# A change to a kernel

A Trainium2 kernel in Tile. Each change is traced through the code before it is run; then its result is given, and at the end why.

## The inputs

From the reference program:

~~~python
kernel_name = 'mk_adaln_d1_jaxref_r4_e0b12a'
_drawn_inputs = setup_inputs
def setup_inputs(seed: int=0):
    np.random.seed(seed)
    _w = jnp.asarray
    def _L0_attn_setup():
        import jax, jax.numpy as jnp
        import numpy as np
        key = jax.random.key(seed)
        k1, k2, k3 = jax.random.split(key, 3)
        N, S, D = (8, 512, 256)
        x = jax.random.normal(k1, (N, S, D), dtype=jnp.float32)
        std = np.sqrt(2.0 / D).astype(np.float32)
        w_lhs = jax.random.normal(k2, (1, 1, D), dtype=jnp.float32) * std
        w_rhs = jax.random.normal(k3, (1, 1, D), dtype=jnp.float32) * std
        return {'x': x, 'w_lhs': w_lhs, 'w_rhs': w_rhs}
    _L0_attn_in = _L0_attn_setup()
    def _L0_ffn_setup():
        import jax, jax.numpy as jnp
        import numpy as np
        HIDDEN = 256
        INTER = 1024
        key = jax.random.key(seed)
        k1, k2, k3, k4, k5 = jax.random.split(key, 5)
        hidden_states = jax.random.normal(k1, (4, 512, HIDDEN), dtype=jnp.float32)
        W1 = jax.random.normal(k2, (HIDDEN, INTER), dtype=jnp.float32) * (1.0 / np.sqrt(HIDDEN))
        b1 = jax.random.normal(k3, (INTER,), dtype=jnp.float32) * 0.02
        W2 = jax.random.normal(k4, (INTER, HIDDEN), dtype=jnp.float32) * (1.0 / np.sqrt(INTER))
        b2 = jax.random.normal(k5, (HIDDEN,), dtype=jnp.float32) * 0.02
        return {'hidden_states': hidden_states, 'W1': W1, 'b1': b1, 'W2': W2, 'b2': b2}
    _L0_ffn_in = _L0_ffn_setup()
    _L0_c = _w((lambda *s: np.random.randn(*s).astype(np.float32) * 0.05)(8, 256))
    _L0_wmod = _w((lambda *s: np.random.randn(*s).astype(np.float32) * 0.05)(256, 6 * 256) * 256 ** (-0.5))
    _d = {'L0_attn_x': _L0_attn_in['x'], 'L0_attn_w_lhs': _L0_attn_in['w_lhs'], 'L0_attn_w_rhs': _L0_attn_in['w_rhs'], 'L0_ffn_W1': _L0_ffn_in['W1'], 'L0_ffn_b1': _L0_ffn_in['b1'], 'L0_ffn_W2': _L0_ffn_in['W2'], 'L0_ffn_b2': _L0_ffn_in['b2'], 'L0_c': _L0_c, 'L0_wmod': _L0_wmod}
    _x0 = _d['L0_attn_x']
    _d['L0_attn_x'] = jax.random.normal(jax.random.fold_in(jax.random.key(seed), 1), (8, 1024, 256), dtype=_x0.dtype)
    del _x0
    return _d
def setup_inputs(seed=0):
    import zlib
    import numpy as np
    out = dict(_drawn_inputs(seed))
    spreads = {}
    factors = {'L0_attn_w_lhs': 8.0, 'L0_attn_w_rhs': 8.0, 'L0_ffn_b1': 8.0, 'L0_ffn_b2': 8.0}
    for name, (base, spread) in spreads.items():
        noise = np.random.default_rng([zlib.crc32(name.encode()), seed]).standard_normal(out[name].shape)
        drawn = base * np.exp(spread * noise) if base else spread * noise
        out[name] = jnp.asarray(drawn.astype(out[name].dtype))
    for name, factor in factors.items():
        out[name] = (out[name] * factor).astype(out[name].dtype)
    return out
~~~

## The kernel

This version passes the check below.

~~~python
from contextlib import ExitStack
import concourse.bass as bass
import concourse.tile as tile
from concourse import bass_isa, mybir
from concourse.bass import ds, ts
from concourse.masks import make_identity
from concourse._compat import with_exitstack
F32 = mybir.dt.float32
F32R = mybir.dt.float32r
AF = mybir.ActivationFunctionType
ALU = mybir.AluOpType
PSUM = bass.MemoryType.PSUM
P = 128
EPS = 1e-5
GATE_MIN = 0.25
@with_exitstack
def adaln_block_kernel(
    ctx: ExitStack,
    tc: tile.TileContext,
    x: bass.AP,
    w_lhs: bass.AP,
    w_rhs: bass.AP,
    W1: bass.AP,
    b1: bass.AP,
    W2: bass.AP,
    b2: bass.AP,
    c: bass.AP,
    wmod: bass.AP,
    out: bass.AP,
):
    nc = tc.nc
    B, S, D = x.shape
    INTER = W1.shape[1]
    ND = D // P
    NI = INTER // P
    H = 512
    NH = S // H
    TH = H // P
    NT = S // P
    G = B * NH
    HW = D + 2
    const = ctx.enter_context(tc.tile_pool(name="const", bufs=1))
    sb = ctx.enter_context(tc.tile_pool(name="sb", bufs=2))
    ps = ctx.enter_context(tc.tile_pool(name="ps", bufs=2, space=PSUM))
    dram = ctx.enter_context(tc.tile_pool(name="dram", bufs=1, space=bass.MemoryType.DRAM))
    def bank(tag, name, bufs):
        return ps.tile([P, H], F32, tag=tag, name=name, bufs=bufs)
    def acc_bank(name):
        return bank("acc", name, 4)
    def tr_bank(name):
        return bank("tr", name, 2)
    def s_tile(name):
        return sb.tile([P, H], F32, tag="s", name=name, bufs=12)
    def row_tile(name):
        return sb.tile([P, D], F32, tag="row", name=name, bufs=4)
    c_sb = row_tile("c_sb")[:B]
    nc.sync.dma_start(out=c_sb, in_=c)
    NV = NI + 2 * ND
    vecs = const.tile([NV, P], F32, name="vecs")
    nc.scalar.dma_start(out=vecs[0:NI, :], in_=b1.rearrange("(k p) -> k p", p=P))
    nc.scalar.dma_start(
        out=vecs[NI : NI + ND, :], in_=w_lhs.rearrange("a b (k p) -> (a b k) p", p=P)
    )
    nc.scalar.dma_start(
        out=vecs[NI + ND : NV, :], in_=w_rhs.rearrange("a b (k p) -> (a b k) p", p=P)
    )
    wm = {}
    def load_wm(n, eng):
        for k in range(ND):
            wm[k, n] = s_tile(f"wm_{k}_{n}")
            eng.dma_start(out=wm[k, n], in_=wmod[ts(k, P), ts(n, H)])
    load_wm(0, nc.sync)
    xl_t = {}
    def load_x(b, g):
        t = sb.tile([P, TH, D], F32, tag="xl", name=f"xl_{b}_{g}", bufs=4)
        nc.sync.dma_start(
            out=t, in_=x[b, ds(g * H, H), :].rearrange("(t p) d -> p t d", p=P)
        )
        xl_t[b, g] = t
    load_x(0, 0)
    load_x(0, 1)
    load_wm(1, nc.scalar)
    load_wm(2, nc.scalar)
    b2_sb = row_tile("b2_sb")[:B]
    nc.scalar.dma_start(out=b2_sb, in_=b2.partition_broadcast(B))
    ident = const.tile([P, P], F32, name="ident")
    make_identity(nc, ident)
    neghalf = const.tile([P, TH], F32, name="neghalf")
    nc.gpsimd.memset(neghalf, -0.5)
    den = row_tile("den")[:B]
    nc.scalar.activation(den, c_sb, AF.Exp, scale=-1.0)
    nc.vector.tensor_scalar(den, den, 1.0, None, ALU.add)
    nc.vector.reciprocal(den, den)
    nc.vector.tensor_tensor(den, c_sb, den, ALU.mult)
    pt = tr_bank("pt_c")
    for k in range(ND):
        nc.tensor.transpose(pt[:, ts(k, B)], den[:, ts(k, P)], ident[:B, :B])
    nc.tensor.transpose(pt[:, ds(ND * B, NV)], vecs, ident[:NV, :NV])
    scT = const.tile([P, ND, B], F32, name="scT")
    nc.vector.tensor_copy(scT.rearrange("p k b -> p (k b)"), pt[:, : ND * B])
    cols = const.tile([P, NV], F32, name="cols")
    nc.vector.tensor_copy(cols, pt[:, ds(ND * B, NV)])
    b1_col = lambda i: cols[:, i : i + 1]
    wl_col = lambda k: cols[:, NI + k : NI + k + 1]
    wr_col = lambda k: cols[:, NI + ND + k : NI + ND + k + 1]
    colmod = const.tile([P, 2 * 2 * ND, B], F32, name="colmod")
    def mod_cols(which):
        pc = tr_bank(f"pmc_{which}")
        for j in range(2):
            for k2 in range(ND):
                at = (3 * which + j) * D + k2 * P
                for k in range(ND):
                    nc.tensor.matmul(
                        pc[:, ts(j * ND + k2, B)],
                        lhsT=wm[k, at // H][:, ds(at % H, P)],
                        rhs=scT[:, k, :],
                        start=(k == 0),
                        stop=(k == ND - 1),
                    )
        v = lambda j: colmod[:, ds((2 * which + j) * ND, ND), :].rearrange("p k b -> p (k b)")
        nc.vector.tensor_copy(v(0), pc[:, : ND * B])
        nc.vector.tensor_scalar(v(1), pc[:, ds(ND * B, ND * B)], 1.0, None, ALU.add)
    def shift_col(which, k, b):
        return colmod[:, 2 * which * ND + k, b : b + 1]
    def scale_col(which, k, b):
        return colmod[:, (2 * which + 1) * ND + k, b : b + 1]
    rows_d = dram.tile([4, B, D], F32, name="rows_d")
    mod_t = {}
    def mod_rows(s0, n):
        pm = acc_bank(f"pm_{s0}")[:B, : n * D]
        at = s0 * D
        for k in range(ND):
            nc.tensor.matmul(
                pm, lhsT=scT[:, k, :], rhs=wm[k, at // H][:, ds(at % H, n * D)],
                start=(k == 0), stop=(k == ND - 1),
            )
        m = s_tile(f"mod_{s0}")[:B, : n * D]
        nc.scalar.copy(m, pm)
        for j in range(n):
            mod_t[s0 + j] = m[:, ts(j, D)]
    def gate(s):
        v = mod_t[s]
        sign = row_tile(f"sign_{s}")[:B]
        nc.vector.tensor_scalar(sign, v, 0.0, 2.0, ALU.is_ge, ALU.mult)
        nc.vector.tensor_scalar(sign, sign, -1.0, None, ALU.add)
        nc.vector.scalar_tensor_tensor(v, v, -1.0, v, ALU.mult, ALU.max)
        nc.vector.scalar_tensor_tensor(v, v, GATE_MIN, sign, ALU.max, ALU.mult)
    def store_rows():
        sa, ca, ga, gb = (mod_t[s] for s in (0, 1, 2, 5))
        gate(2)
        nc.gpsimd.tensor_scalar(ca, ca, 1.0, None, ALU.add)
        nc.gpsimd.tensor_tensor(ca, ca, ga, ALU.mult)
        nc.sync.dma_start(out=rows_d[0], in_=ca)
        nc.gpsimd.tensor_tensor(sa, sa, ga, ALU.mult)
        nc.sync.dma_start(out=rows_d[1], in_=sa)
        gate(5)
        nc.sync.dma_start(out=rows_d[2], in_=gb)
        nc.gpsimd.tensor_tensor(b2_sb, b2_sb, gb, ALU.mult)
        nc.sync.dma_start(out=rows_d[3], in_=b2_sb)
    rows_t = {}
    GATE_A, SHIFT_A, GATE_B, BIAS_B = range(4)
    def load_rows(b):
        for s in range(4):
            t = sb.tile([P, D], F32, tag=f"r{s}", name=f"r{s}_{b}", bufs=2)
            nc.sync.dma_start(out=t, in_=rows_d[s, b : b + 1].partition_broadcast(P))
            rows_t[b, s] = t
    w1h = const.tile([P, ND, INTER], F32R, name="w1h")
    w1l = const.tile([P, ND, INTER], F32R, name="w1l")
    w2h = const.tile([P, NI, D], F32R, name="w2h")
    w2l = const.tile([P, NI, D], F32R, name="w2l")
    def split(hi, lo, src, eng):
        if eng is nc.scalar:
            nc.scalar.copy(hi, src)
        else:
            nc.vector.tensor_copy(hi, src)
        nc.vector.tensor_tensor(lo, src, hi.bitcast(F32), ALU.subtract)
    def stage(name):
        return sb.tile([P, H], F32, tag="pl", name=name, bufs=NT)
    def load_w1(k, j):
        t = stage(f"w1s_{k}_{j}")
        nc.sync.dma_start(out=t, in_=W1[ts(k, P), ts(j, H)])
        split(w1h[:, k, ts(j, H)], w1l[:, k, ts(j, H)], t, nc.scalar)
    def load_w2(j):
        t = stage(f"w2s_{j}")
        nc.sync.dma_start(
            out=t.rearrange("p (i d) -> p i d", d=D),
            in_=W2[ds(j * 2 * P, 2 * P), :].rearrange("(i p) d -> p i d", p=P),
        )
        sl = lambda w: w[:, ts(j, 2), :].rearrange("p i d -> p (i d)")
        split(sl(w2h), sl(w2l), t, nc.scalar)
    def norm_stats(mv, src, name):
        st = sb.tile([P, nc.vector.BN_STATS_DIM], F32, tag="st", name=f"st_{name}", bufs=4)
        nc.vector.bn_stats(st, src)
        nc.vector.bn_aggr(mv, st)
    def rstd_of(r, var, n):
        nc.vector.tensor_scalar(r, var, EPS, None, ALU.add)
        nc.gpsimd.tensor_tensor(r, r, neghalf[:, :n], ALU.pow)
    hh = [const.tile([P, HW], F32R, name=f"hh_{t}") for t in range(NT)]
    hl = [const.tile([P, D], F32R, name=f"hl_{t}") for t in range(NT)]
    for t in range(NT):
        nc.gpsimd.memset(hh[t][:, D:HW].bitcast(F32), 1.0)
    T_t, st_t = {}, {}
    def ln1_stats(b, g):
        xl = xl_t[b, g]
        mv = sb.tile([P, TH, 2], F32, tag="mva", name=f"mva_{b}_{g}")
        r = sb.tile([P, TH], F32, tag="ra", name=f"ra_{b}_{g}")
        for t in range(TH):
            norm_stats(mv[:, t, :], xl[:, t, :], f"a{b}_{g}_{t}")
        rstd_of(r, mv[:, :, 1], TH)
        st_t[b, g] = (mv, r)
    def ln1_apply(b, g, t):
        mv, r = st_t[b, g]
        v = xl_t[b, g][:, t, :]
        nc.vector.tensor_scalar(
            v, v, mv[:, t, 0:1], r[:, t : t + 1], ALU.subtract, ALU.mult
        )
    def transpose_h(b, g, k):
        h = xl_t[b, g]
        if k == 0:
            for n in ("lh", "ll", "rh", "rl"):
                T_t[n, b, g] = sb.tile(
                    [P, ND, H], F32R, tag=f"{n}{g}", name=f"{n}_{b}_{g}", bufs=1
                )
        pt = tr_bank(f"pth_{b}_{g}_{k}")
        for t in range(TH):
            nc.tensor.transpose(pt[:, ts(t, P)], h[:, t, ts(k, P)], ident)
        nc.scalar.activation(
            pt, pt, AF.Identity, bias=shift_col(0, k, b), scale=scale_col(0, k, b)
        )
        for n, w in (("l", wl_col(k)), ("r", wr_col(k))):
            nc.scalar.activation(T_t[n + "h", b, g][:, k, :], pt, AF.Copy, scale=w)
        T_t[b, g, k] = pt
    def transpose_h_low(b, g, k):
        pt = T_t[b, g, k]
        for n, w in (("l", wl_col(k)), ("r", wr_col(k))):
            hi, lo = T_t[n + "h", b, g][:, k, :], T_t[n + "l", b, g][:, k, :]
            nc.vector.scalar_tensor_tensor(
                lo, pt, w, hi.bitcast(F32), ALU.mult, ALU.subtract
            )
    def split_h(b, t):
        src = xl_t[b, t // TH][:, t % TH, :]
        split(hh[t][:, :D], hl[t], src, nc.scalar)
    S_t, M_t = {}, {}
    def put(b, g, j, c0, src):
        n = src.shape[1]
        if (b, g, j) not in S_t:
            S_t[b, g, j] = s_tile(f"s_{b}_{g}_{j}")
        nc.scalar.copy(S_t[b, g, j][:, ds(c0, n)], src)
        if (b, g) not in M_t:
            M_t[b, g] = sb.tile([P, H], F32, tag="m", name=f"m_{b}_{g}", bufs=2)
            assert n == H
            nc.vector.tensor_copy(M_t[b, g], src)
        else:
            m = M_t[b, g][:, ds(c0, n)]
            nc.vector.tensor_tensor(m, src, m, ALU.max)
    def score_rows(b, gt, i, gs, c0):
        pa = acc_bank(f"ps_{b}_{gt}_{i}_{gs}")
        o = pa[:, c0:H]
        n = 0
        for k in range(ND):
            for wn, mn in (("rh", "lh"), ("rh", "ll"), ("rl", "lh")):
                nc.tensor.matmul(
                    o,
                    lhsT=T_t[wn, b, gt][:, k, ts(i, P)],
                    rhs=T_t[mn, b, gs][:, k, c0:H],
                    start=(n == 0),
                    stop=(n == 3 * ND - 1),
                )
                n += 1
        return o
    def mirror(bank_of, name, src, c0, n, dst):
        pt = bank_of(f"{name}_{c0}")
        for q in range(n):
            nc.tensor.transpose(pt[:, ts(q, P)], S_t[src[q]][:, ts(c0, P)], ident)
        put(*dst, 0, pt[:, : n * P])
    def scores(b, g):
        base = g * TH
        def direct(gt, i, c0):
            put(b, g, gt * TH + i, c0, score_rows(b, gt, i, g, c0))
        D_ = [lambda i=i: direct(g, i, min(i, TH - 2) * P) for i in range(TH)]
        diag = [(b, g, base + q) for q in range(TH)]
        M_ = [
            lambda i=i: mirror(
                tr_bank, f"pts_{b}_{g}", diag, i, min(i, TH - 2), (b, g, base + i)
            )
            for i in range(1, TH)
        ]
        if g == 1:
            return D_, M_, [], []
        E_ = [lambda i=i: direct(1, i, 0) for i in range(TH)]
        below = [(b, 0, TH + q) for q in range(TH)]
        Z_ = [
            lambda i=i: mirror(acc_bank, f"ptq_{b}", below, i, TH, (b, 1, i))
            for i in range(TH)
        ]
        return D_, M_, E_, Z_
    def column_max(b, g):
        mb = sb.tile([P, H], F32, tag="mb", name=f"mb_{b}_{g}", bufs=1)
        nc.gpsimd.partition_all_reduce(mb, M_t[b, g], P, bass_isa.ReduceOp.max)
        M_t[b, g, "all"] = mb
    P_t = {}
    def shift(b, g, j, eng=nc.gpsimd):
        s = S_t[b, g, j]
        eng.tensor_tensor(s, s, M_t[b, g, "all"], ALU.subtract)
    def expo(b, g, j):
        e = acc_bank(f"e_{b}_{g}_{j}")
        nc.scalar.activation(e, S_t[b, g, j], AF.Exp)
        ph = sb.tile([P, H], F32R, tag="ph", name=f"ph_{b}_{g}_{j}", bufs=NT)
        pl = sb.tile([P, H], F32R, tag="pl", name=f"pl_{b}_{g}_{j}", bufs=NT)
        split(ph, pl, e, nc.scalar)
        P_t[b, g, j] = (ph, pl)
    x2_t, xr_t, h2_t = {}, {}, {}
    def load_xr(b, g, i):
        t = sb.tile([P, D], F32, tag="xr", name=f"xr_{b}_{g}_{i}", bufs=4)
        nc.sync.dma_start(out=t, in_=x[b, ds((g * TH + i) * P, P), :])
        xr_t[b, g, i] = t
    def shift_x(b, g, i):
        t = xr_t[b, g, i]
        nc.gpsimd.tensor_tensor(t, t, rows_t[b, SHIFT_A], ALU.add)
    def attend_part(b, g, i, j):
        ph, pl = P_t[b, g, j]
        for n, (w, m, wd) in enumerate(((ph, hh, HW), (ph, hl, D), (pl, hh, HW))):
            nc.tensor.matmul(
                x2_t[b, g, i, "o"][:, :wd],
                lhsT=w[:, ts(i, P)],
                rhs=m[j][:, :wd],
                start=(j == 0 and n == 0),
                stop=(j == NT - 1 and n == 2),
            )
    def attend(b, g, i):
        x2_t[b, g, i, "o"] = acc_bank(f"po_{b}_{g}_{i}")
        for j in range(NT):
            attend_part(b, g, i, j)
    def residual(b, g, i):
        po = x2_t[b, g, i, "o"]
        x2 = sb.tile([P, D], F32, tag="x2", name=f"x2_{b}_{g}_{i}", bufs=9)
        mv = sb.tile([P, 2], F32, tag="mvb", name=f"mvb_{b}_{g}_{i}", bufs=4)
        r = sb.tile([P, 1], F32, tag="rb", name=f"rb_{b}_{g}_{i}", bufs=4)
        x2_t[b, g, i] = x2
        st_t[b, g, i] = (mv, r)
        rl = sb.tile([P, 1], F32, tag="rl", name=f"rl_{b}_{g}_{i}", bufs=4)
        nc.vector.reciprocal(rl, po[:, D : D + 1])
        nc.vector.scalar_tensor_tensor(
            x2, po[:, :D], rl, rows_t[b, GATE_A], ALU.mult, ALU.mult
        )
        nc.vector.tensor_tensor(x2, x2, xr_t[b, g, i], ALU.add)
        norm_stats(mv, x2, f"b{b}_{g}_{i}")
        rstd_of(r, mv[:, 1:2], 1)
    def ln2_apply(b, g, i):
        mv, r = st_t[b, g, i]
        xn = row_tile(f"xn_{b}_{g}_{i}")
        st_t[b, g, i, "x"] = xn
        nc.vector.tensor_scalar(
            xn, x2_t[b, g, i], mv[:, 0:1], r, ALU.subtract, ALU.mult
        )
    def ln2_transpose(b, g, i):
        if i == 0:
            h2_t[b, g] = tuple(
                sb.tile([P, ND, H], F32R, tag=f"h2{n}", name=f"h2{n}_{b}_{g}", bufs=1)
                for n in "hl"
            )
        xn = st_t[b, g, i, "x"]
        pt = tr_bank(f"ptx_{b}_{g}_{i}")[:, :D]
        for k in range(ND):
            nc.tensor.transpose(pt[:, ts(k, P)], xn[:, ts(k, P)], ident)
        for k in range(ND):
            v = pt[:, ts(k, P)]
            nc.scalar.activation(
                v, v, AF.Identity, bias=shift_col(1, k, b), scale=scale_col(1, k, b)
            )
        hi, lo = (h2[:, :, ts(i, P)] for h2 in h2_t[b, g])
        src = pt.rearrange("p (k s) -> p k s", k=ND)
        nc.scalar.copy(hi, src)
        h2_t[b, g, i] = lambda: nc.vector.tensor_tensor(lo, src, hi.bitcast(F32), ALU.subtract)
    def bias_x2(b, g, i):
        x2 = x2_t[b, g, i]
        nc.gpsimd.tensor_tensor(x2, x2, rows_t[b, BIAS_B], ALU.add)
    f_t, y_t = {}, {}
    def up(b, g, i):
        hi, lo = h2_t[b, g]
        pf = acc_bank(f"pf_{b}_{g}_{i}")
        n = 0
        for k in range(ND):
            for w, m in ((w1h, hi), (w1h, lo), (w1l, hi)):
                nc.tensor.matmul(
                    pf, lhsT=w[:, k, ts(i, P)], rhs=m[:, k, :],
                    start=(n == 0), stop=(n == 3 * ND - 1),
                )
                n += 1
        fh = sb.tile([P, H], F32R, tag="fh", name=f"fh_{b}_{g}_{i}", bufs=3)
        fl = sb.tile([P, H], F32R, tag="fl", name=f"fl_{b}_{g}_{i}", bufs=3)
        f_t[b, g, i] = (fh, fl)
        return pf
    def activate(b, g, i, pf):
        fh, fl = f_t[b, g, i]
        nc.scalar.activation(pf, pf, AF.Relu, bias=b1_col(i))
        split(fh, fl, pf, nc.scalar)
    def down(b, g, i, tiles=range(TH)):
        if (b, g) not in y_t:
            y_t[b, g] = [bank("y", f"py_{b}_{g}_{t}", 2) for t in range(TH // 2)]
        fh, fl = f_t[b, g, i]
        for t in tiles:
            for n, (w, m) in enumerate(((fh, w2h), (fh, w2l), (fl, w2h))):
                nc.tensor.matmul(
                    y_t[b, g][t // 2][:, ts(t % 2, D)],
                    lhsT=w[:, ts(t, P)],
                    rhs=m[:, i, :],
                    start=(i == 0 and n == 0 and t % 2 == 0),
                    stop=(i == NI - 1 and n == 2),
                    skip_group_check=True,
                )
    fin_t = {}
    def finish_gate(b, g, t):
        y = row_tile(f"y_{b}_{g}_{t}")
        fin_t[b, g, t] = y
        nc.vector.tensor_tensor(
            y, y_t[b, g][t // 2][:, ts(t % 2, D)], rows_t[b, GATE_B], ALU.mult
        )
    def finish_add(b, g, t, eng=nc.gpsimd):
        x2 = x2_t[b, g, t]
        eng.tensor_tensor(x2, x2, fin_t[b, g, t], ALU.add)
        nc.sync.dma_start(out=out[b, ds((g * TH + t) * P, P), :], in_=x2)
    LAG = 2
    KEEP = 2
    EXPS = {1: (0,), 2: (1,), 3: (2, 3), 4: (4,), 5: (5,), 6: (6,), 7: (7,)}
    def score_phase(two, ln, kept):
        D_, M_, E_, Z_ = scores(*two) if two else ([], [], [], [])
        T_ = lambda i: ln2_transpose(*ln, i)
        L_ = lambda i: h2_t[(*ln, i)]()
        K_ = [lambda i=i, t=t: down(*kept, i, (t,)) for i in range(NI - KEEP, NI) for t in range(TH)]
        K_ = K_ if kept else []
        if not two:
            ln2_apply(*ln, TH - 1)
            seq = K_[:2] + [lambda: T_(TH - 2)] + K_[2:] + [lambda: T_(TH - 1)]
            for f in seq:
                f()
            L_(TH - 2)
            L_(TH - 1)
            return
        D_[0]()
        ln2_apply(*ln, TH - 1)
        D_[1]()
        T_(TH - 2)
        D_[2]()
        L_(TH - 2)
        D_[3]()
        fill = E_ if E_ else [lambda n=n: [f() for f in K_[n : n + 1]] for n in range(4)]
        fill[0]()
        for i in range(3):
            M_[i]()
            fill[i + 1]()
        column_max(*two)
        T_(TH - 1)
        L_(TH - 1)
        for f in Z_:
            f()
        for f in K_ if E_ else K_[4:]:
            f()
    mod_cols(0)
    mod_rows(0, 2)
    mod_rows(2, 1)
    mod_rows(5, 1)
    mod_cols(1)
    store_rows()
    load_rows(0)
    for g in range(NH):
        ln1_stats(0, g)
        for t in range(TH):
            ln1_apply(0, g, t)
        for k in range(ND):
            transpose_h(0, g, k)
            transpose_h_low(0, g, k)
    for i in range(TH):
        load_xr(0, 0, i)
    D_, M_, E_, Z_ = scores(0, 0)
    for f in D_ + E_[:1]:
        f()
    for f, e in zip(M_, E_[1:]):
        f()
        e()
    column_max(0, 0)
    for f in Z_:
        f()
    load_x(1, 0)
    load_x(1, 1)
    for t in range(NT):
        split_h(0, t)
    for k in range(ND):
        for j in range(INTER // H):
            load_w1(k, j)
    for j in range(NI // 2):
        load_w2(j)
    for i in range(TH):
        x2_t[0, 0, i, "o"] = acc_bank(f"po_0_0_{i}") if i < 2 else bank("y", f"po_0_0_{i}", 2)
    for j in range(NT):
        shift(0, 0, j, nc.vector if j % 3 == 0 else nc.gpsimd)
        expo(0, 0, j)
        for i in range(TH):
            attend_part(0, 0, i, j)
    for i in range(TH):
        shift_x(0, 0, i)
        residual(0, 0, i)
        if i:
            ln2_apply(0, 0, i - 1)
        if i >= 2:
            ln2_transpose(0, 0, i - 2)
            h2_t[0, 0, i - 2]()
    score_phase((0, 1), (0, 0), None)
    for g in range(NH):
        ln1_stats(1, g)
        for t in range(TH):
            ln1_apply(1, g, t)
    prev = None
    for q in range(G):
        cur = divmod(q, NH)
        nxt = divmod(q + 1, NH) if q + 1 < G else None
        two = divmod(q + 2, NH) if q + 2 < G else None
        nb = cur[0] + 1
        first = cur[1] == 0 and nb < B
        second = cur[1] == NH - 1 and nb < B
        if second:
            load_rows(nb)
            if nb + 1 < B:
                load_x(nb + 1, 0)
                load_x(nb + 1, 1)
        if nxt:
            for i in range(TH):
                load_xr(*nxt, i)
            for j in range(NT):
                shift(*nxt, j)
            for i in range(TH):
                shift_x(*nxt, i)
        for i in range(NI):
            pf = up(*cur, i)
            if prev and i < 2:
                for t in range(2 * i, 2 * i + 2):
                    finish_gate(*prev, t)
            activate(*cur, i, pf)
            if nxt:
                for j in EXPS.get(i, ()):
                    expo(*nxt, j)
            if first and i in (3, 5):
                transpose_h(nb, 0, (i - 3) // 2)
                transpose_h_low(nb, 0, (i - 3) // 2)
            if second:
                split_h(nb, i)
                if nb + 1 < B:
                    if i in (2, 5):
                        ln1_stats(nb + 1, (i - 2) // 3)
                    if i in (3, 4, 6, 7):
                        for t in range(2):
                            ln1_apply(nb + 1, i // 6, (i - 3) % 3 * 2 + t)
            if prev and i == 2:
                for t in range(TH):
                    finish_add(*prev, t)
            if LAG <= i < NI + LAG - KEEP:
                down(*cur, i - LAG)
        for i in range(NI - LAG, NI - KEEP):
            down(*cur, i)
        if nxt:
            for i in range(TH):
                attend(*nxt, i)
                if first and i < ND:
                    transpose_h(nb, 1, i)
                if i >= 2:
                    ln2_transpose(*nxt, i - 2)
                residual(*nxt, i)
                if i:
                    ln2_apply(*nxt, i - 1)
                if first and i < ND:
                    transpose_h_low(nb, 1, i)
                if i >= 2:
                    h2_t[(*nxt, i - 2)]()
                bias_x2(*cur, i)
            score_phase(two, nxt, cur)
        else:
            for i in range(NI - KEEP, NI):
                down(*cur, i)
        prev = cur
    for t in range(TH):
        bias_x2(*prev, t)
    for t in range(TH):
        finish_gate(*prev, t)
        finish_add(*prev, t, nc.vector)
_INS = [
    "L0_attn_x",
    "L0_attn_w_lhs",
    "L0_attn_w_rhs",
    "L0_ffn_W1",
    "L0_ffn_b1",
    "L0_ffn_W2",
    "L0_ffn_b2",
    "L0_c",
    "L0_wmod",
]
def kernel(**inputs):
    import numpy as _np
    import concourse.bacc as _bacc
    import concourse.tile as _tile
    from concourse import mybir as _mybir
    from concourse.bass_utils import run_bass_kernel_spmd as _run
    nc = _bacc.Bacc("TRN2", target_bir_lowering=False, num_devices=1)
    arrays, args = {}, []
    for name in _INS:
        a = _np.ascontiguousarray(inputs[name])
        arrays[f"in_{name}_dram"] = a
        args.append(
            nc.dram_tensor(
                f"in_{name}_dram", a.shape, _mybir.dt.from_np(a.dtype), kind="ExternalInput"
            ).ap()
        )
    shape = tuple(inputs["L0_attn_x"].shape)
    args.append(nc.dram_tensor("out_0_dram", shape, F32, kind="ExternalOutput").ap())
    E = _mybir.EngineType
    with _tile.TileContext(nc) as tc:
        with tc.manual_schedule(engines={E.PE, E.Activation, E.DVE, E.Pool}):
            adaln_block_kernel(tc, *args)
    r = _run(nc, [arrays], core_ids=[0])
    return r.results[0]["out_0_dram"]
~~~

## The check

Each version is built for the chip and then run in the instruction-level simulator with its race detector on. The run must end, and the outputs must be finite and agree with the reference within bounds. A version can fail by a data race, a semaphore race, a deadlock, NaN or inf, wrong values, a read of memory that it has not written, or a refusal by the build. The simulator fills memory that was never written with NaN and refuses most reads of bytes that still belong to an earlier tile. Tile gives a tile its slot at its first write; tiles of one tag take their slots in the order in which the code first writes them, while other ready work may be reordered; a deadlock over slots is found when the kernel is built.

## Change 1, to the kernel above

~~~diff
--- before.py
+++ after.py
@@ -174,20 +174,30 @@
         else:
             nc.vector.tensor_copy(hi, src)
         nc.vector.tensor_tensor(lo, src, hi.bitcast(F32), ALU.subtract)
-    def stage(name):
-        return sb.tile([P, H], F32, tag="pl", name=name, bufs=NT)
-    def load_w1(k, j):
-        t = stage(f"w1s_{k}_{j}")
-        nc.sync.dma_start(out=t, in_=W1[ts(k, P), ts(j, H)])
-        split(w1h[:, k, ts(j, H)], w1l[:, k, ts(j, H)], t, nc.scalar)
-    def load_w2(j):
-        t = stage(f"w2s_{j}")
-        nc.sync.dma_start(
-            out=t.rearrange("p (i d) -> p i d", d=D),
-            in_=W2[ds(j * 2 * P, 2 * P), :].rearrange("(i p) d -> p i d", p=P),
-        )
-        sl = lambda w: w[:, ts(j, 2), :].rearrange("p i d -> p (i d)")
-        split(sl(w2h), sl(w2l), t, nc.scalar)
+    w1_t, w2_t = {}, {}
+    def load_weights():
+        for k in range(ND):
+            for j in range(INTER // H):
+                t = sb.tile([P, H], F32, tag=f"f{'hl'[j]}", name=f"w1s_{k}_{j}", bufs=3)
+                nc.sync.dma_start(out=t, in_=W1[ts(k, P), ts(j, H)])
+                w1_t[k, j] = t
+        for j in range(2):
+            t = sb.tile([P, NI // 2, D], F32, tag="xl", name=f"w2s_{j}", bufs=4)
+            nc.sync.dma_start(
+                out=t,
+                in_=W2[ds(j * INTER // 2, INTER // 2), :].rearrange("(i p) d -> p i d", p=P),
+            )
+            w2_t[j] = t
+    def split_w1():
+        for j in range(INTER // H):
+            for k in range(ND):
+                split(w1h[:, k, ts(j, H)], w1l[:, k, ts(j, H)], w1_t[k, j], nc.scalar)
+    def split_w2():
+        flat = lambda v: v.rearrange("p i d -> p (i d)")
+        for j in range(NI // 2):
+            sl = lambda w: flat(w[:, ts(j, 2), :])
+            src = flat(w2_t[j // 2][:, ts(j % 2, 2), :])
+            split(sl(w2h), sl(w2l), src, nc.scalar)
     def norm_stats(mv, src, name):
         st = sb.tile([P, nc.vector.BN_STATS_DIM], F32, tag="st", name=f"st_{name}", bufs=4)
         nc.vector.bn_stats(st, src)
@@ -422,6 +432,7 @@
         nc.sync.dma_start(out=out[b, ds((g * TH + t) * P, P), :], in_=x2)
     LAG = 2
     KEEP = 2
+    SUBS = {0: (0, 1), 1: (2,), 2: (3, 4), 3: (5,), 4: (6, 7)}
     EXPS = {1: (0,), 2: (1,), 3: (2, 3), 4: (4,), 5: (5,), 6: (6,), 7: (7,)}
     def score_phase(two, ln, kept):
         D_, M_, E_, Z_ = scores(*two) if two else ([], [], [], [])
@@ -456,20 +467,21 @@
             f()
         for f in K_ if E_ else K_[4:]:
             f()
-    mod_cols(0)
-    mod_rows(0, 2)
-    mod_rows(2, 1)
-    mod_rows(5, 1)
-    mod_cols(1)
-    store_rows()
-    load_rows(0)
+    load_weights()
     for g in range(NH):
         ln1_stats(0, g)
+    mod_cols(0)
+    for g in range(NH):
         for t in range(TH):
             ln1_apply(0, g, t)
         for k in range(ND):
             transpose_h(0, g, k)
             transpose_h_low(0, g, k)
+        if g == 0:
+            mod_rows(0, 2)
+            mod_rows(2, 1)
+            mod_rows(5, 1)
+            mod_cols(1)
     for i in range(TH):
         load_xr(0, 0, i)
     D_, M_, E_, Z_ = scores(0, 0)
@@ -481,35 +493,33 @@
     column_max(0, 0)
     for f in Z_:
         f()
+    store_rows()
+    load_rows(0)
+    for t in range(NT):
+        split_h(0, t)
     load_x(1, 0)
     load_x(1, 1)
-    for t in range(NT):
-        split_h(0, t)
-    for k in range(ND):
-        for j in range(INTER // H):
-            load_w1(k, j)
-    for j in range(NI // 2):
-        load_w2(j)
+    split_w1()
     for i in range(TH):
         x2_t[0, 0, i, "o"] = acc_bank(f"po_0_0_{i}") if i < 2 else bank("y", f"po_0_0_{i}", 2)
     for j in range(NT):
-        shift(0, 0, j, nc.vector if j % 3 == 0 else nc.gpsimd)
+        shift(0, 0, j, nc.vector if j == 0 else nc.gpsimd)
         expo(0, 0, j)
-        for i in range(TH):
+        for i in range(TH - 1):
             attend_part(0, 0, i, j)
+    for j in range(NT):
+        attend_part(0, 0, TH - 1, j)
     for i in range(TH):
         shift_x(0, 0, i)
+    for i in range(TH):
         residual(0, 0, i)
         if i:
             ln2_apply(0, 0, i - 1)
         if i >= 2:
             ln2_transpose(0, 0, i - 2)
             h2_t[0, 0, i - 2]()
+    split_w2()
     score_phase((0, 1), (0, 0), None)
-    for g in range(NH):
-        ln1_stats(1, g)
-        for t in range(TH):
-            ln1_apply(1, g, t)
     prev = None
     for q in range(G):
         cur = divmod(q, NH)
@@ -526,12 +536,14 @@
         if nxt:
             for i in range(TH):
                 load_xr(*nxt, i)
-            for j in range(NT):
-                shift(*nxt, j)
-            for i in range(TH):
-                shift_x(*nxt, i)
         for i in range(NI):
             pf = up(*cur, i)
+            if nxt:
+                for j in SUBS.get(i, ()):
+                    shift(*nxt, j)
+                if i == 5:
+                    for t in range(TH):
+                        shift_x(*nxt, t)
             if prev and i < 2:
                 for t in range(2 * i, 2 * i + 2):
                     finish_gate(*prev, t)
@@ -544,13 +556,14 @@
                 transpose_h_low(nb, 0, (i - 3) // 2)
             if second:
                 split_h(nb, i)
-                if nb + 1 < B:
-                    if i in (2, 5):
-                        ln1_stats(nb + 1, (i - 2) // 3)
-                    if i in (3, 4, 6, 7):
-                        for t in range(2):
-                            ln1_apply(nb + 1, i // 6, (i - 3) % 3 * 2 + t)
-            if prev and i == 2:
+            lb = 1 if q == 0 else nb + 1
+            if lb < B and (second or q == 0):
+                if i in (0, 3):
+                    ln1_stats(lb, i // 3)
+                if i in (1, 2, 4, 5):
+                    for t in range(2):
+                        ln1_apply(lb, i // 3, (i % 3 - 1) * 2 + t)
+            if prev and i == 6:
                 for t in range(TH):
                     finish_add(*prev, t)
             if LAG <= i < NI + LAG - KEEP:
~~~

### Trace

Step 1. Hunks in order.
- Loaders: `stage`, `load_w1` and `load_w2` on tag "pl" go. `load_weights` puts four W1 tiles on tags "fh" and "fl" (bufs 3) and two W2 tiles on "xl" (bufs 4). `split_w1` and `split_w2` write w1h, w1l, w2h and w2l.
- `SUBS` is a new table of shift indices.
- Prologue: weights are loaded and LN1 statistics taken first. `mod_rows` and the second `mod_cols` move between the two transpose groups. `store_rows` and `load_rows(0)` move behind the `Z_` loop. This touches tags "s", "row", "r0".."r3" and the DRAM tile rows_d.
- First attention: `split_h` order, the shift engine choice, row tile 3 attended separately, `shift_x` hoisted, `split_w2` late, LN1 of batch 1 removed.
- Main loop: shift and shift_x are spread over i. LN1 of `lb` is at i 0..5, and `finish_add` moves from i==2 to i==6.

Step 2. Loaders. `tag=f"f{'hl'[j]}"` with j in 0,1 makes two tiles in fh and two in fl, each [128,512] fp32, within three slots and of the size of the later F32R tiles. `W1[ts(k, P), ts(j, H)]` is 128x512. The W2 tile is [128,4,256], the size of an xl tile. `w2_t[j // 2][:, ts(j % 2, 2), :]` gives row blocks 2j and 2j+1 of W2: for j=3, tile 1, blocks 2..3, which are global blocks 6 and 7. That matches `w2h[:, ts(3, 2), :]`. The splits precede the first `up` and the first `down`.

Step 3. Slots of "xl". First writes: xl_0_0, xl_0_1, w2s_0, w2s_1 fill four. `load_x(1, 0)` needs xl_0_0 back, whose last readers are `split_h(0, t)`, printed just before. Batch 2's loads at q=1 use the w2s slots, freed by `split_w2`. No cycle here.

Step 4. Slots of "s", `bufs=12`. First writes in order: `load_wm` for n=0,1,2 with ND=2 makes 6 tiles. `mod_rows(0, 2)`, `(2, 1)`, `(5, 1)` make mod_0, mod_2 and mod_5. Total is 9, and the six wm tiles are last read by `mod_cols(1)`, so they return before the scores. The mod tiles are held by `mod_t` and are last read in `store_rows` (`gate(2)`, the Pool products, `dma_start(out=rows_d[2], in_=gb)`).

Previously `store_rows` came before `scores(0, 0)`. Question: do three held mod tiles leave room for the scores?

Step 5. Tiles that scores(0,0) first writes. `D_` puts j=0..3: 4 tiles. `M_` puts into `(b, g, base + i)`, i=1..3, which exist already. `E_` puts j=4..7: 4 tiles. `Z_` puts into `(b, 1, i)`, i=0..3: 4 new tiles. That is 12.

In the old code 12 score tiles met 12 free slots. In the new code the running count is 3 mods + 4 + 4 = 11 after `E_`, and 12 after Z_[0] creates s_0_1_0. Z_[1] needs a thirteenth slot for s_0_1_1.

Step 6. Which tile could return one? The eight S(0,0,j) are last read in `expo(0, 0, j)`, after the prologue's `Z_`. S(0,1,0) is read later still. Only mod_0, mod_2 and mod_5 can return, and they return when the operations of `store_rows` are done.

Step 7. Can `store_rows` run while Z_[1] waits? `manual_schedule` names PE, Activation, DVE and Pool, so their order is taken as that of the code. `put` in Z_[1] issues `nc.scalar.copy(S_t[b, g, j]..., src)` on ScalarE, which waits for the slot. Then comes `nc.vector.tensor_tensor(m, src, m, ALU.max)` on VectorE, since Z_[0] already created M_t[0,1]. Both read `src`, the same PSUM bank `ptq_0_1`.

Does the max have to follow the copy? Tile orders two engines' accesses to one bank of a tensor, and the Trainium skill's PSUM page says a ScalarE read and a VectorE read of one bank and quadrant collide, so the two reads need that order. The max therefore waits for the copy.

`gate(2)` in `store_rows` begins with `nc.vector.tensor_scalar(sign, v, 0.0, 2.0, ...)`, behind that max on VectorE. The Pool products of `ca` and `sa` read `ga`, written by `gate(2)`, so they wait too. The gate(5) reads of mod_5 are on VectorE behind gate(2).

Step 8. The cycle is: the scalar copy into s_0_1_1 waits for a mod tile's release. The release waits for `store_rows`. `store_rows` waits on VectorE behind the Z_[1] max. The max waits for the scalar copy. Reordering of SP's DMAs does not cut it, because the release needs compute reads by VectorE. Nor can a later s tile take an earlier place, since first writes of one tag go in code order. With fewer tiles it would have closed: 12 minus 3 is 9 and 12 are needed.

Step 9. Remaining places, briefly. "row": c_sb, b2_sb and den are live early; the sign tiles come later, within four. y tiles take four row slots at i=0,1 and hold them until i=6; no other row tile is made inside the i loop, and xn comes after it, so that closes.

"x2" has 9: four prev, four cur, and one spare for the first nxt residual, with prev's stores issued at i=6.

Step 10. `SUBS` against `EXPS`: shift 0,1 at i=0 before expo 0 at i=1; shift 3,4 at i=2 before expo 3 at i=3; shift 6,7 at i=4 before expo 6 at i=6. Each precedes its read. `shift_x` at i=5 precedes `residual`.

LN1 at q=0: `lb`=1, statistics of group 0 at i=0, applies at i=1 (t 0,1) and i=2 (t 2,3), and `transpose_h(1, 0, 0)` at i=3 follows. Group 1: statistics at i=3, applies at 4 and 5, transposed in the attend loop. At q=1, lb=2 is loaded in that same iteration.

Step 11. First attention: four `po_0_0` banks are two acc and two y. Expo uses the other two acc banks. Tile 3's bank starts its matmuls after all eight P pairs; ph and pl have `bufs=NT`=8, so they all fit. Bank-wide start flags touch only that tile's bank y.

Step 12. Forecast. The only fault found is the shortage in tag "s", and it holds on every schedule that keeps the engines' code order: the thirteenth tile can never get a slot. It should appear as a slot deadlock when the kernel is built, before any value is computed.

Verdict before the run: it deadlocks (chance of passing: 5 in 100).

### Result

The version deadlocked.

~~~text
DeadlockException: Deadlock detected!
Tile xl_1_0_459 (needed by I-460, InstDMACopy from kernel.py::76) is waiting for a slot of tag 'xl' of pool 'sb' (bufs=4); all of that tag's slots are held by w2s_0_150, w2s_1_152, xl_0_0_78, xl_0_1_80.
Tile xr_0_1_0_781 (needed by I-782, InstDMACopy from kernel.py::325) is waiting for a slot of tag 'xr' of pool 'sb' (bufs=4); all of that tag's slots are held by xr_0_0_0_279, xr_0_0_1_281, xr_0_0_2_283, xr_0_0_3_285.
Tile s_0_1_1_398 (needed by I-399, InstTensorCopy from kernel.py::258) is waiting for a slot of tag 's' of pool 'sb' (bufs=12); all of that tag's slots are held by mod_0_228, mod_2_233, mod_5_238, s_0_0_0_294, s_0_0_1_305, s_0_0_2_315, s_0_0_3_325, s_0_0_4_335, s_0_0_5_349, s_0_0_6_364, s_0_0_7_379, s_0_1_0_389.
If the tiles on a line above must be live at the same time, raise bufs= for their tag or give some of them another tag.
  line 628, in kernel: with _tile.TileContext(nc) as tc:
~~~

## Trying a fix

Steps 5 to 8 found this. `s_0_1_1_398` is step 5's thirteenth tile; `mod_0_228`, `mod_2_233` and `mod_5_238` are the three holders that `store_rows()` must free. The `xl` and `xr` lines wait downstream. The repair must print `store_rows()` ahead of the `Z_` loop.

~~~diff
--- before.py
+++ after.py
@@ -491,8 +491,8 @@
         f()
         e()
+    store_rows()
     column_max(0, 0)
     for f in Z_:
         f()
-    store_rows()
     load_rows(0)
     for t in range(NT):
~~~

Before `Z_`, three mod tiles and eight score tiles take 11 of 12 slots. The gates and Pool products now need nothing from `Z_`, so the three mods return and all 12 score tiles fit. `load_rows(0)` still follows the stores. The `xl` and `xr` waits should then clear through `split_h` and `residual`. The remaining risk is a fault in the later regrouped loop that this deadlock hid; recounts of "row", "x2" and the banks show none. Chance of passing: 90 in 100.

The patched version passed the check.

The run confirms that the build ends and the values agree; the patched version was not run on a chip. The patch cures the fault, and `load_rows(0)` stays late. It gives up part of the deferral: the gates and Pool products now precede `column_max(0, 0)` and `Z_`. "must print `store_rows()` ahead" is too strong: three more slots in `s_tile`, if space allows, would also end the shortage.

## Why change 1 failed

A tag's slots are held until the last readers of its tiles finish, and on an engine whose instructions keep the order of the code, as the trace takes it for the four named in `manual_schedule`, an instruction that waits for a slot holds back what follows it. The message shows the waiting tile and the holders of the slots; the link between them is read from the code. In the kernel before change 1, `store_rows` was printed ahead of the scores, so the mod tiles could return without anything that the scores compute, and the whole tag was free for them.

On a chip. The build stops while the instructions are being ordered, so no program exists and nothing reaches a chip.

The trace in hindsight. The forecast was right, and steps 4 to 8 decided it.

Step 4 has one false detail: "the six wm tiles are last read by `mod_cols(1)`". That call covers columns 768 to 1279, so it reads wm[k, 1] and wm[k, 2], four tiles; wm[k, 0] is last read by `mod_rows(0, 2)`. All six still return before the scores, so the count stands.

Step 7's code order under `manual_schedule` rests on an assumption about unprinted code. The message confirms the deadlock, but not the VectorE link itself. The pass of the patched version fits the account, since it only moves `store_rows()`, and it showed no second fault.

To carry over. When a block holding the last readers of some tiles is moved behind code that first writes more tiles of the same tag, count held plus new tiles against `bufs`, and check whether the releasing instructions sit behind the one that waits.
